# A change to a kernel

A Trainium2 kernel in raw Bass. Each change is traced through the code before it is run; then its result is given, and at the end why.

## The inputs

From the reference program:

~~~python
kernel_name = 'mk_xattn_seq_d2_seqx_r8_9a1179'
~~~

The reference program's inputs, by name, type and shape:

~~~text
x: float32 [4, 256, 256]
ctx_1024: float32 [4, 1601, 128]
mask_BxS2_bk0: bool [4, 1601]
L0_xattn_ln_q_g: float32 [256]
L0_xattn_ln_q_b: float32 [256]
L0_xattn_Wq: float32 [256, 1024]
L0_xattn_Wkv: float32 [128, 2048]
L0_xattn_Wo: float32 [1024, 256]
L0_xattn_attn_gate: float32 [1]
L0_xattn_ln_ff_g: float32 [256]
L0_xattn_ln_ff_b: float32 [256]
L0_xattn_W1: float32 [256, 1024]
L0_xattn_W2: float32 [1024, 256]
L0_xattn_ff_gate: float32 [1]
L1_xattn_W_mem: float32 [256, 128]
L1_xattn_W_gate: float32 [256, 512]
L1_xattn_b_gate: float32 [256]
L1_xattn_norm_w: float32 [256]
~~~

## The kernel

This version passes the check below. Parts that the changes do not touch are left out, as marked.

~~~python
import concourse.bass as bass
from concourse import mybir
from contextlib import ExitStack
F32 = mybir.dt.float32
F32R = mybir.dt.float32r
U8 = mybir.dt.uint8
ACT = mybir.ActivationFunctionType
ALU = mybir.AluOpType
AX = mybir.AxisListType
P = 128
BIG = 2.0 ** 100
RECIPROCAL_PARTS = 4
PAIRS = 8
KEY_GROUPS = 7
SCORE_STEPS = 8
AHEAD = {"S": PAIRS, "M": PAIRS, "N": PAIRS, "R": PAIRS, "K": PAIRS, "L": PAIRS, "A": PAIRS, "D": PAIRS, "E": PAIRS,
         "F": PAIRS, "V": PAIRS // 2, "G": PAIRS // 2, "O": 1, "H": 1, "T": 1, "B": 1, "C": 1, "P": 1, "X": 1, "Z": 1,
         "W": 1, "I": 1}
FULL_EXTRAS = {2: "G.3", 3: "T.1.0 T.1.1 T.1.2", 4: "T.1.3 T.1.4", 5: "W.1", 6: "G.4", 7: "G.5", 9: "O.0 H.0 G.6"}
COLUMN_EXTRAS = {2: "B.1", 3: "X.1", 4: "C.1 Z.1", 5: "P.1.0 P.1.1", 7: "I.1"}
def items(words):
    return [(w[0],) + tuple(int(n) for n in w.split(".")[1:]) for w in words.split()]
def row_phase(j):
    out = []
    for g in range(KEY_GROUPS):
        out += [("S", j, g), ("M", j + 1, g)]
    return out + [("M", j + 1, SCORE_STEPS - 1)]
def full_phase(j):
    units = range(4) if j % 2 == 0 else range(4, KEY_GROUPS)
    n = j // 2 + 1
    out = [("N", j + 1)] + items(FULL_EXTRAS.get(j, ""))
    for c in range(4):
        out += [("K", j + 2, c), ("L", j + 2, c), ("E", j - 1, c)]
        if c < len(units):
            out.append(("V", n, units[c]))
    return out + [("F", j - 1), ("R", j + 1)]
def column_phase(j):
    return items(COLUMN_EXTRAS.get(j, "")) + [("A", j), ("D", j)]
def body_order():
    return [i for j in range(2, PAIRS + 2) for i in row_phase(j) + full_phase(j) + column_phase(j)]
def first_order(body):
    ahead = [i for i in body if i[1] >= AHEAD[i[0]]]
    early = items("X.1 B.1 Z.1 W.1 G.4 T.1.0 T.1.1 T.1.2 T.1.3 T.1.4 C.1 P.1.0 P.1.1")
    return early + [i for i in ahead if i not in early]
def cross_attention_kernel(nc, x, media, media_mask, ln_q_g, ln_q_b, Wq, Wkv, Wo, attn_gate,
                           ln_ff_g, ln_ff_b, W1, W2, ff_gate, W_mem, W_gate, b_gate, norm_w, out):
    BATCH, TOK, DIM = x.shape
    KEYS, MED = media.shape[1:]
    INNER = Wq.shape[1]
    FF = W1.shape[1]
    HD = 64
    QT = TOK // P
    DT = DIM // P
    FT = FF // P
    KT = -(-KEYS // P)
    TAIL = KEYS - (KT - 1) * P
    GROUPS = -(-KT // 2)
    KPAD = KEYS + KEYS % 2
    assert QT == 2 and DT == 2 and MED == P and TOK == 256 and KT % 2 == 1
    CHUNKS = [(0, 402), (402, 802), (802, 1202), (1202, KPAD)]
    NCH = len(CHUNKS)
    HALVES = [(0, 802), (802, KEYS)]
    LN_EPS, RMS_EPS = 1e-5, 1e-6
    Q_SCALE = HD ** -0.5
    L1_SCALE = float(DIM) ** -0.5
    TURN = 3
    TUNITS = -(-KT // TURN)
    assert (INNER // (2 * HD), GROUPS, NCH * QT, TUNITS) == (PAIRS, KEY_GROUPS, SCORE_STEPS, 5)
    ABANKS = 4
    BODY = body_order()
    FIRST = first_order(BODY)
    LAST = [i for i in BODY if i[1] < AHEAD[i[0]]]
    assert sorted(FIRST) == sorted(i for i in BODY if i[1] >= AHEAD[i[0]])
    USES_BANK = "TWGKVRAOM"
    def side_banks():
        table, n = {}, 0
        for item in BODY:
            if item[0] == "M":
                n += n % 2
            if item[0] in USES_BANK:
                table[item] = n % ABANKS
                n += 2 if item[0] == "M" else 1
        return table
    BANK = side_banks()
    def banks_of(item):
        return [BANK[item] + i for i in range(2 if item[0] == "M" else 1)]
    def back(item):
        return (item[0], item[1] - AHEAD[item[0]]) + item[2:]
    def occupants(order, held):
        table, held = {}, dict(held)
        for item in order:
            if item[0] in USES_BANK:
                table[item] = [held[k] for k in banks_of(item) if k in held]
                for k in banks_of(item):
                    held[k] = item
        return table, held
    IN_FIRST, held = occupants(FIRST, {})
    held = {k: back(i) for k, i in held.items()}
    IN_BODY, held_after = occupants(BODY, held)
    assert held == {k: back(i) for k, i in held_after.items()}
    IN_LAST, _ = occupants(LAST, held)
# ... lines 102 to 105 left out
    LANES = 2
    assert BATCH % LANES == 0
    with ExitStack() as ctx:
        phase = ExitStack()
        def sb(name, shape, dt=F32):
            return ctx.enter_context(nc.sbuf_tensor(name, shape, dt))
        def ph(name, shape, dt=F32):
            return phase.enter_context(nc.sbuf_tensor(name, shape, dt))
        def sem(name):
            return ctx.enter_context(nc.semaphore(name))
        ident = sb("ident", [P, P])
        ones = sb("ones", [P, P])
# ... lines 118 to 124 left out
        rstd = sb("rstd", [P, LANES, QT])
        nat0 = sb("nat0", [P, KT, MED])
        wk_hi, wk_lo = ph("wk_hi", [P, INNER], F32R), ph("wk_lo", [P, INNER], F32R)
        wv_hi, wv_lo = ph("wv_hi", [P, INNER], F32R), ph("wv_lo", [P, INNER], F32R)
# ... lines 129 to 135 left out
        mask8 = ph("mask8", [P, BATCH, KEYS], U8)
        inv8 = ph("inv8", [P, KEYS], U8)
        msum = ph("msum", [P, 6])
        qs = ph("qs", [P, 1])
        normrows = ph("normrows", [4 * DT, P])
        identr = ph("identr", [P, P], F32R)
        z = ph("z", [P, QT, DIM])
        zt = ph("zt", [P, DT, TOK])
        ot = ph("ot", [P, PAIRS, TOK])
        v = ph("v", [P, 2, KT, 2 * P])
        ring = ph("ring", [P, GROUPS, 2, 2, TOK])
        raw_kv = ring[:, 0:2, :, :, :].rearrange("p g h i q -> p (g h i q)")
        acc = ph("acc", [P, 2, 2, TOK])
        mx = ph("mx", [P, QT, 2, NCH])
        m4 = ph("m4", [P, QT, 2])
        negl = ph("negl", [P, QT, 2, HD], F32R)
        nm = ph("nm", [P, TOK], F32R)
        od = ph("od", [P, 2 * TOK])
        rec = ph("rec", [P, TOK])
        phase.close()
        w1 = ph("w1", [P, DT, FF])
        raw_wg = ph("raw_wg", [P, DT, 2 * DIM])
        wm = ph("wm", [P, DT, MED])
        bgate = ph("bgate", [1, DIM])
        wg = ph("wg", [P, 2 * DT, DIM])
        wmt = ph("wmt", [MED, DIM])
        w2 = ph("w2", [P, FT, DIM])
        normw = ph("normw", [P, DIM])
        nat1 = ph("nat1", [P, KT, MED])
        nats = [nat0, nat1]
        def lanes(name, shape, dt=F32):
            return [ph(f"{name}{lane}", shape, dt) for lane in range(LANES)]
        mts_hi, mts_lo = lanes("t_mt_hi", [MED, KPAD], F32R), lanes("t_mt_lo", [MED, KPAD], F32R)
        zs = lanes("t_z", [P, QT, DIM])
# ... lines 170 to 173 left out
        p1s = lanes("t_p1", [P, QT, KPAD])
        pts = lanes("t_pt", [P, KT, TOK])
        uts = lanes("t_u", [MED, TOK])
        cxs = lanes("t_cx", [P, QT, DIM])
# ... lines 178 to 186 left out
        l1sum = lanes("t_sum", [P, QT])
        ctx.enter_context(phase)
        psum = ctx.enter_context(nc.psum_tensor("psum", [P, 4096], F32))
        score_set = [psum[:, 1024 * i:1024 * (i + 1)] for i in range(2)]
        aux = [psum[:, 512 * i:512 * (i + 1)] for i in range(4, 8)]
        aux_pair = [psum[:, 1024 * i:1024 * (i + 1)].rearrange("p (h n) -> p h n", h=2) for i in (2, 3)]
        wide = psum[:, 0:1024]
        wide_next = psum[:, 1024:1536]
        lane_psum = [psum[:, 2048 * lane:2048 * (lane + 1)] for lane in range(LANES)]
        lane_bank = [[lane_psum[lane][:, 512 * i:512 * (i + 1)] for i in range(4)] for lane in range(LANES)]
        PER = {"media_in": 32,
               "t_full": TUNITS, "w_full": 1, "g_full": PAIRS // 2, "k_full": NCH * PAIRS, "v_full": GROUPS * PAIRS // 2,
               "m_full": 2 * SCORE_STEPS * PAIRS, "r_full": PAIRS, "s_full": 2 * GROUPS * PAIRS, "ad_full": PAIRS,
               "o_full": 1,
               "k_hi": NCH * PAIRS, "v_in": GROUPS * PAIRS // 2, "q_hi": PAIRS // 2, "zt_in": 1, "nm_in": PAIRS,
               "p_ready": GROUPS * PAIRS, "od_in": PAIRS, "mt_hi": 2,
               "k_lo": NCH * PAIRS, "m_max": SCORE_STEPS * PAIRS, "m4_ready": PAIRS, "negl_ready": PAIRS,
               "q_lo": PAIRS // 2, "mt_in": TUNITS, "rec_ready": RECIPROCAL_PARTS * PAIRS, "ot_ready": PAIRS,
               "x1_ready": 1, "mt_mixed": 2, "mt_lo": 2, "inv_ready": 1, "qs_ready": 1, "var_ready": 1, "z_ready": 1,
               "maskrow_ready": 1, "attention_step": 7,
               "acc_done": GROUPS * PAIRS, "rstd_ready": 1}
        NAMES = list(PER) + """norms_in norms_psum norms_ready kv_in wq_in weights_in consts identity kv_hi kv_split
            gates_ready gate_weights_in wmt_psum wmt_ready late_weights_in x0_in x_in mask0_in tail_step""".split()
        LANE_NAMES = """media_in media_t_psum media_hi media_lo pad_ready var_ready rstd_ready z_ready zt_psum zt_ready
            ff1_psum gelu_ready ff2_psum x2_ready x2t_psum x2t_ready gm_psum gm_hi_ready gm_lo_ready l1_scores
            l1_max l1_exp pt_psum pt_act pt_dve u_psum u_ready ctx_psum ctx_ready ct_psum ct_ready gate_psum
            gate_ready fused_ready square_ready ssq_ready rms_ready out_ready out_stored""".split()
        S = {n: sem("s_" + n) for n in NAMES}
        S.update({(n, lane): sem(f"s_{n}_{lane}") for n in LANE_NAMES for lane in range(LANES)})
        TAIL_STEPS = 7 * LANES
        START = {(n, lane): by for n, by in (("u_psum", 1), ("gate_ready", 1), ("out_stored", 16))
                 for lane in range(LANES)}
        def need(eng, name, b, per, k):
            eng.wait_ge(S[name], b * per + (k + START.get(name, 0)))
        def upto(eng, name, b, k):
            if not isinstance(b, int):
                assert k > 0, (name, k)
                eng.wait_ge(S[name], b * PER[name] + k)
            elif b * PER[name] + k > 0:
                eng.wait_ge(S[name], b * PER[name] + k)
        def emptied(eng, b, item):
            kind, n = item[0], item[1]
            if kind == "K":
                upto(eng, "k_lo", b, n * NCH + item[2] + 1)
            elif kind == "V":
                upto(eng, "v_in", b, n * GROUPS + item[2] + 1)
            elif kind == "M":
                upto(eng, "m_max", b, n * SCORE_STEPS + item[2] + 1)
            elif kind == "T":
                upto(eng, "mt_in", b, n * TUNITS + item[2] + 1)
            elif kind == "R":
                upto(eng, "nm_in", b, n + 1)
            elif kind == "A":
                upto(eng, "od_in", b, n + 1)
            elif kind == "W":
                upto(eng, "zt_in", b, n + 1)
            elif kind == "G":
                upto(eng, "q_lo", b, n + 1)
            elif kind == "O":
                upto(eng, "x1_ready", b, n + 1)
        def split_mm(dst, parts):
            for n, (a, m) in enumerate(parts):
                mm = nc.tensor.matmul(dst, a, m, start=(n == 0), stop=(n == len(parts) - 1))
            return mm
        def rows_of(t):
            return P if t < KT - 1 else TAIL
        def turned(u):
            return u * TURN * P, min((u + 1) * TURN * P, KEYS)
        block = ctx.enter_context(nc.Block())
        @block.sync
        def _(sp):
            for name, value in START.items():
                sp.sem_inc(S[name], value)
            sp.dma_start(xs[:, 0, :, :], x_v[0, :, :, :]).then_inc(S["x0_in"], 16)
            sp.dma_start(mask8[:, 0, :], media_mask[0:1, :].broadcast_to([P, KEYS])).then_inc(S["mask0_in"], 16)
            sp.dma_start(nat0[:, 0:KT - 1, :], media_full[0, :, :, :]).then_inc(S["media_in"], 16)
            sp.dma_start(nat0[0:TAIL, KT - 1, :], media_tail[0, :, :]).then_inc(S["media_in"], 16)
            for i, row in enumerate((ln_q_g, ln_q_b, ln_ff_g, ln_ff_b)):
                sp.dma_start(normrows[i * DT:(i + 1) * DT, :], row.rearrange("(t p) -> t p", p=P))\
# ... lines 266 to 277 left out
            with sp.Fori(0, BATCH - 1) as b:
                upto(sp, "t_full", b, TUNITS)
                sp.dma_start(nat0[:, 0:KT - 1, :], media_full[b + 1, :, :, :]).then_inc(S["media_in"], 16)
                sp.dma_start(nat0[0:TAIL, KT - 1, :], media_tail[b + 1, :, :]).then_inc(S["media_in"], 16)
            upto(sp, "t_full", BATCH - 1, TUNITS)
            upto(sp, "g_full", BATCH - 1, PAIRS // 2)
# ... lines 284 to 297 left out
            with sp.Fori(0, BATCH // LANES) as it:
                for lane in range(LANES):
                    need(sp, ("u_psum", lane), it, 1, 0)
                    sp.dma_start(nats[lane][:, 0:KT - 1, :], media_full[it * LANES + lane, :, :, :])\
                        .then_inc(S["media_in", lane], 16)
                    sp.dma_start(nats[lane][0:TAIL, KT - 1, :], media_tail[it * LANES + lane, :, :])\
                        .then_inc(S["media_in", lane], 16)
                for lane in range(LANES):
                    need(sp, ("out_ready", lane), it, QT, QT)
                    sp.dma_start(out_v[it * LANES + lane, :, :, :], ress[lane][:, :, :]).then_inc(S["out_stored", lane], 16)
            for lane in range(LANES):
                sp.wait_ge(S["out_stored", lane], 16 * (BATCH // LANES) + START["out_stored", lane])
        @block.gpsimd
        def _(pool):
            nc.gpsimd.memset(ident[:, :], 0.0).then_inc(S["identity"], 1)
            pool.wait_ge(S["identity"], 1)
            nc.gpsimd.affine_select(out=ident[:, :], in_=ident[:, :], compare_op=ALU.not_equal, fill=1.0,
                                    base=0, pattern=[[-1, P]], channel_multiplier=1).then_inc(S["identity"], 1)
            nc.gpsimd.memset(mhalf[:, :], -0.5).then_inc(S["identity"], 1)
            pool.wait_ge(S["identity"], 3)
            def reciprocal_root(lane, done):
                nc.gpsimd.tensor_tensor(rstd[:, lane, :], var[:, lane, :], mhalf[:, :], ALU.pow).then_inc(S[done], 1)
            def sums(b, next_batch):
                for j in range(PAIRS):
                    n0 = j * GROUPS
                    upto(pool, "p_ready", b, n0 + 2)
                    if j or isinstance(b, int):
                        upto(pool, "ad_full", b, j)
                    else:
                        pool.wait_ge(S["ad_full"], b * PER["ad_full"])
                    nc.gpsimd.tensor_tensor(acc[:, :, :, :], ring[:, 0, :, :, :], ring[:, 1, :, :, :], ALU.add)\
                        .then_inc(S["acc_done"], 1)
                    for g in range(2, GROUPS - 1):
                        upto(pool, "p_ready", b, n0 + g + 1)
                        upto(pool, "acc_done", b, n0 + g - 1)
                        nc.gpsimd.tensor_tensor(acc[:, :, :, :], acc[:, :, :, :], ring[:, g, :, :, :], ALU.add)\
                            .then_inc(S["acc_done"], 1)
                    upto(pool, "acc_done", b, n0 + GROUPS - 2)
                    nc.gpsimd.tensor_tensor(acc[:, :, 0, :], acc[:, :, 0, :], acc[:, :, 1, :], ALU.add)\
                        .then_inc(S["acc_done"], 1)
                    upto(pool, "p_ready", b, n0 + GROUPS)
                    upto(pool, "acc_done", b, n0 + GROUPS - 1)
                    nc.gpsimd.tensor_tensor(acc[0:TAIL, :, 0, :], acc[0:TAIL, :, 0, :],
                                            ring[0:TAIL, GROUPS - 1, :, 0, :], ALU.add).then_inc(S["acc_done"], 1)
                    if next_batch and j == 3:
                        upto(pool, "var_ready", b, 2)
                        reciprocal_root(0, "rstd_ready")
            upto(pool, "var_ready", 0, 1)
            reciprocal_root(0, "rstd_ready")
            sums(0, True)
            with pool.Fori(1, BATCH - 1) as b:
                sums(b, True)
            sums(BATCH - 1, False)
            with pool.Fori(0, BATCH // LANES) as it:
                for lane in range(LANES):
                    need(pool, ("var_ready", lane), it, 1, 1)
                    reciprocal_root(lane, ("rstd_ready", lane))
                for lane in range(LANES):
                    need(pool, ("ssq_ready", lane), it, 1, 1)
                    reciprocal_root(lane, ("rms_ready", lane))
        @block.scalar
        def _(act):
            def attention(b, order):
                if order is FIRST:
                    act.wait_ge(S["norms_psum"], 1)
                    nc.scalar.copy(norms[:, :, :], score_set[0][:, 0:4 * DT].rearrange("p (a t) -> p a t", a=4))\
                        .then_inc(S["norms_ready"], 1)
                    act.wait_ge(S["norms_ready"], 1)
                for item in order:
                    kind, n = item[0], item[1]
                    if order is FIRST and item == ("T", 1, 0):
                        act.wait_ge(S["kv_in"], 16)
                        nc.scalar.copy(wk_hi[:, :], raw_kv[:, 0:INNER]).then_inc(S["kv_hi"], 1)
                        nc.scalar.copy(wv_hi[:, :], raw_kv[:, INNER:2 * INNER]).then_inc(S["kv_hi"], 1)
                    if kind in USES_BANK:
                        bank = aux[BANK[item]]
                    if kind == "P":
                        c0, c1 = HALVES[item[2]]
                        upto(act, "mt_mixed", b, 2 * n + item[2] + 1)
                        nc.scalar.copy(mt_hi[:, c0:c1], mt[:, c0:c1]).then_inc(S["mt_hi"], 1)
                    elif kind == "W":
                        upto(act, "w_full", b, n + 1)
# ... lines 380 to 383 left out
                    elif kind == "G":
                        upto(act, "g_full", b, n + 1)
                        upto(act, "qs_ready", b, n // (PAIRS // 2) + 1)
                        m = 2 * n % PAIRS
                        nc.scalar.activation(q_hi[:, m:m + 2, :], bank.rearrange("p (a q) -> p a q", a=2),
                                             ACT.Copy, scale=qs[:, 0:1]).then_inc(S["q_hi"], 1)
                    elif kind == "K":
                        c0, c1 = CHUNKS[item[2]]
                        upto(act, "k_full", b, n * NCH + item[2] + 1)
                        nc.scalar.copy(k_hi[:, n % 2, c0:c1], bank[:, 0:c1 - c0]).then_inc(S["k_hi"], 1)
                    elif kind == "V":
                        u = item[2]
                        upto(act, "v_full", b, n * GROUPS + u + 1)
                        r = rows_of(2 * u)
                        w = 2 if 2 * u + 1 < KT else 1
                        nc.scalar.copy(v[0:r, n % 2, 2 * u:2 * u + w, :],
                                       bank[0:r, 0:w * 256].rearrange("p (t n) -> p t n", t=w))\
                            .then_inc(S["v_in"], 1)
                    elif kind == "R":
                        upto(act, "r_full", b, n + 1)
                        nc.scalar.copy(nm[:, :], bank[:, 0:TOK]).then_inc(S["nm_in"], 1)
                    elif kind == "D":
                        upto(act, "ad_full", b, n + 1)
                        upto(act, "ot_ready", b, n)
                        nc.scalar.copy(od[:, :], aux[BANK[("A", n)]]).then_inc(S["od_in"], 1)
                    elif kind == "S":
                        g = item[2]
                        m = n * GROUPS + g
                        upto(act, "s_full", b, 2 * (m + 1))
                        if g < GROUPS - 1:
                            nc.scalar.activation(ring[:, g, :, :, :],
                                                 score_set[m % 2].rearrange("p (h i q) -> p h i q", h=2, i=2),
                                                 ACT.Exp).then_inc(S["p_ready"], 1)
                        else:
                            nc.scalar.activation(ring[0:TAIL, g, :, 0, :],
                                                 score_set[m % 2].rearrange("p (h i q) -> p h i q", h=2, i=2)
                                                 [0:TAIL, :, 0, :], ACT.Exp).then_inc(S["p_ready"], 1)
            attention(-1, FIRST)
            act.wait_ge(S["weights_in"], 16 * 3)
            nc.scalar.activation(gates[:, :], gates[:, :], ACT.Tanh).then_inc(S["gates_ready"], 1)
            with act.Fori(0, BATCH - 1) as b:
                attention(b, BODY)
            attention(BATCH - 1, LAST)
            act.wait_ge(S["wmt_psum"], 1)
            nc.scalar.copy(wg[:, :, :], wide.rearrange("p (f n) -> p f n", f=2 * DT))
            nc.scalar.copy(wmt[:, :], wide_next[:, 0:DIM]).then_inc(S["wmt_ready"], 1)
            act.wait_ge(S["x1_ready"], BATCH)
            with act.Fori(0, BATCH // LANES) as it:
                for lane in range(LANES):
                    for half, (c0, c1) in enumerate(((0, 1024), (1024, KEYS))):
                        need(act, ("media_t_psum", lane), it, 2, half + 1)
                        nc.scalar.copy(mts_hi[lane][:, c0:c1], lane_psum[lane][:, c0:c1])\
                            .then_inc(S["media_hi", lane], 1)
# ... lines 437 to 471 left out
                for lane in range(LANES):
                    need(act, ("u_psum", lane), it, 1, 1)
                    nc.scalar.copy(uts[lane][:, :], lane_bank[lane][3][:, 0:TOK]).then_inc(S["u_ready", lane], 1)
                for lane in range(LANES):
                    need(act, ("ct_psum", lane), it, 1, 1)
# ... lines 477 to 489 left out
        def _(dve):
# ... lines 491 to 500 left out
            def attention(b, order):
                steps[0] = 0
                def step(instruction):
                    steps[0] += 1
                    instruction.then_inc(S["attention_step"], 1)
                    upto(dve, "attention_step", b, PER["attention_step"] + steps[0])
                for item in order:
# ... lines 508 to 542 left out
                    elif kind == "T":
# ... lines 544 to 546 left out
                        nc.vector.scalar_tensor_tensor(mt[:, c0:c1], inv8[:, c0:c1], 0.5, bank[:, 0:c1 - c0],
                                                       ALU.is_lt, ALU.mult).then_inc(S["mt_in"], 1)
                    elif kind == "C":
                        upto(dve, "mt_in", b, (n + 1) * TUNITS)
                        step(nc.vector.reduce_sum(msum[:, 4:5], mt[:, :], axis=AX.X))
                        step(nc.vector.tensor_scalar(msum[:, 5:6], msum[:, 4:5], msum[:, 3:4], None, ALU.mult))
                        for c0, c1 in HALVES:
                            nc.vector.scalar_tensor_tensor(mt[:, c0:c1], inv8[:, c0:c1], msum[:, 5:6], mt[:, c0:c1],
                                                           ALU.mult, ALU.add).then_inc(S["mt_mixed"], 1)
                    elif kind == "P":
                        c0, c1 = HALVES[item[2]]
# ... lines 558 to 567 left out
                    elif kind == "G":
                        upto(dve, "q_hi", b, n + 1)
                        m = 2 * n % PAIRS
                        nc.vector.scalar_tensor_tensor(q_lo[:, m:m + 2, :], bank.rearrange("p (a q) -> p a q", a=2),
                                                       qs[:, 0:1], q_hi[:, m:m + 2, :].bitcast(F32),
                                                       ALU.mult, ALU.subtract).then_inc(S["q_lo"], 1)
                    elif kind == "L":
                        c0, c1 = CHUNKS[item[2]]
                        upto(dve, "k_hi", b, n * NCH + item[2] + 1)
                        nc.vector.tensor_tensor(k_lo[:, n % 2, c0:c1], aux[BANK[("K",) + item[1:]]][:, 0:c1 - c0],
                                                k_hi[:, n % 2, c0:c1].bitcast(F32), ALU.subtract)\
                            .then_inc(S["k_lo"], 1)
                    elif kind == "M":
                        c, t = divmod(item[2], QT)
                        c0, c1 = CHUNKS[c]
                        upto(dve, "m_full", b, 2 * (n * SCORE_STEPS + item[2] + 1))
                        nc.vector.tensor_reduce(mx[:, t, :, c], aux_pair[BANK[item] // 2][:, :, 0:min(c1, KEYS) - c0],
                                                axis=AX.X, op=ALU.max).then_inc(S["m_max"], 1)
                    elif kind == "N":
                        upto(dve, "m_max", b, (n + 1) * SCORE_STEPS)
                        nc.vector.tensor_reduce(m4[:, :, :], mx[:, :, :, :], axis=AX.X, op=ALU.max)\
                            .then_inc(S["m4_ready"], 1)
                        upto(dve, "m4_ready", b, n + 1)
                        if order is FIRST:
                            dve.wait_ge(S["consts"], 2)
                        nc.vector.tensor_scalar(negl[:, :, :, 0:HD // 2],
                                                m4[:, :, :].unsqueeze(3).broadcast_to([P, QT, 2, HD // 2]),
                                                -1.0, None, ALU.mult).then_inc(S["negl_ready"], 1)
                    elif kind == "E":
                        i, w = item[2], TOK // RECIPROCAL_PARTS
                        if i == 0:
                            upto(dve, "od_in", b, n + 1)
                        nc.vector.reciprocal(rec[:, i * w:(i + 1) * w], od[:, TOK + i * w:TOK + (i + 1) * w])\
                            .then_inc(S["rec_ready"], 1)
                    elif kind == "F":
                        upto(dve, "rec_ready", b, (n + 1) * RECIPROCAL_PARTS)
                        if n == PAIRS:
                            upto(dve, "o_full", b, 1)
                        nc.vector.tensor_tensor(ot[:, n % PAIRS, :], od[:, 0:TOK], rec[:, :], ALU.mult)\
                            .then_inc(S["ot_ready"], 1)
                    elif kind == "H":
                        upto(dve, "o_full", b, n + 1)
                        for t in range(QT):
                            last = nc.vector.scalar_tensor_tensor(
                                xs[:, b, t, :], aux[BANK[("O", n)]][:, t * DIM:(t + 1) * DIM], gates[:, 0:1],
                                xs[:, b, t, :], ALU.mult, ALU.add)
                        last.then_inc(S["x1_ready"], 1)
                assert steps[0] in (0, PER["attention_step"]), steps[0]
            attention(-1, FIRST)
            dve.wait_ge(S["x_in"], 32 * (BATCH - 1))
            dve.wait_ge(S["gates_ready"], 1)
# ... lines 619 to 625 left out
            with dve.Fori(0, BATCH // LANES) as it:
                steps[0] = 0
                def step(instruction):
                    steps[0] += 1
                    instruction.then_inc(S["tail_step"], 1)
                    dve.wait_ge(S["tail_step"], it * TAIL_STEPS + steps[0])
# ... lines 632 to 666 left out
                for t in range(QT):
                    for lane in range(LANES):
# ... lines 669 to 672 left out
                        nc.vector.tensor_scalar(l1max[lane][:, t:t + 1], l1top[lane][:, 0:1], l1top[lane][:, 1:2], -1.0,
                                                ALU.max, ALU.mult).then_inc(S["l1_max", lane], 1)
                for lane in range(LANES):
                    for u in range(1, GROUPS, 2):
# ... lines 677 to 688 left out
                for lane in range(LANES):
# ... lines 690 to 692 left out
                    step(nc.vector.tensor_tensor(fused, gate, cxs[lane][:, :, :], ALU.mult))
                    nc.vector.tensor_tensor(fused, fused, x2s[lane][:, :, :], ALU.add).then_inc(S["fused_ready", lane], 1)
                for lane in range(LANES):
                    need(dve, ("square_ready", lane), it, 1, 1)
                    nc.vector.tensor_scalar(var[:, lane, :], l1sum[lane][:, :], 1.0 / DIM, RMS_EPS, ALU.mult, ALU.add)\
                        .then_inc(S["ssq_ready", lane], 1)
                for lane in range(LANES):
# ... lines 700 to 703 left out
                    for t in range(QT):
                        nc.vector.scalar_tensor_tensor(ress[lane][:, t, :], fuseds[lane][:, t, :],
                                                       rstd[:, lane, t:t + 1], normw[:, :],
                                                       ALU.mult, ALU.mult).then_inc(S["out_ready", lane], 1)
            assert steps[0] == TAIL_STEPS, steps[0]
        @block.tensor
        def _(pe):
            mm = nc.tensor.matmul
            HEAD_ROWS = (slice(0, HD), slice(HD, P))
            pe.wait_ge(S["identity"], 3)
            def transpose_tokens(dst, src):
                for t in range(DT):
                    for q in range(QT):
                        last = nc.tensor.transpose(dst[:, t * TOK + q * P:t * TOK + (q + 1) * P],
                                                   src[:, q, t * P:(t + 1) * P], ident[:, :])
                return last
            def attention(b, order):
# ... lines 721 to 725 left out
                for item in order:
# ... lines 727 to 738 left out
                    elif kind == "W":
                        upto(pe, "z_ready", b, n + 1)
                        transpose_tokens(bank, z).then_inc(S["w_full"], 1)
                    elif kind == "G":
                        if order is FIRST and n == PAIRS // 2:
# ... lines 744 to 774 left out
                    elif kind == "M":
# ... lines 776 to 781 left out
                        for h, rows in enumerate(HEAD_ROWS):
                            mm(aux[BANK[item] + h][:, 0:c1 - c0], q_hi[rows, n % PAIRS, t * P:(t + 1) * P],
                               k_hi[rows, n % 2, c0:c1], start=True, stop=True).then_inc(S["m_full"], 1)
                    elif kind == "R":
                        upto(pe, "negl_ready", b, n + 1)
                        for t in range(QT):
                            last = mm(bank[:, t * P:(t + 1) * P], negl[:, t, :, :].rearrange("p h d -> p (h d)"),
                                      identr[:, :], start=True, stop=True)
                        last.then_inc(S["r_full"], 1)
                    elif kind == "S":
                        g = item[2]
# ... lines 793 to 801 left out
                        for i, t in enumerate(tiles):
                            r = rows_of(t)
                            k = slice(t * P, t * P + r)
                            for part in range(4):
                                for h, rows in enumerate(HEAD_ROWS):
# ... lines 807 to 810 left out
                                    c0 = h * 512 + i * TOK
                                    last = mm(score_set[m % 2][0:r, c0:c0 + TOK], keys, against,
                                              start=(part == 0), stop=(part == 3))
                                    if part == 3 and t == tiles[-1]:
                                        last.then_inc(S["s_full"], 1)
                    elif kind == "A":
                        if n % 2 == 0:
                            upto(pe, "v_in", b, (n // 2 + 1) * GROUPS)
                        for t in range(KT):
                            g, i = divmod(t, 2)
                            if i == 0:
                                upto(pe, "p_ready", b, n * GROUPS + g + 1)
                            r = rows_of(t)
                            for h in range(2):
                                d0 = (n % 2) * P + h * HD
                                mm(bank[h * HD:(h + 1) * HD, 0:TOK], v[0:r, (n // 2) % 2, t, d0:d0 + HD],
                                   ring[0:r, g, h, i, :], start=(t == 0), stop=(t == KT - 1))
                    elif kind == "D":
                        if order is LAST and n == PAIRS - 1:
                            pe.wait_ge(S["gate_weights_in"], 16 * 3)
                            for f in range(2 * DT):
                                for t in range(DT):
                                    nc.tensor.transpose(wide[:, f * DIM + t * P:f * DIM + (t + 1) * P],
                                                        raw_wg[:, t, f * P:(f + 1) * P], ident[:, :])
                            for t in range(DT):
                                last = nc.tensor.transpose(wide_next[:, t * P:(t + 1) * P], wm[:, t, :], ident[:, :])
                            last.then_inc(S["wmt_psum"], 1)
                        upto(pe, "acc_done", b, (n + 1) * GROUPS)
                        bank = aux[BANK[("A", n)]]
                        for h in range(2):
                            last = mm(bank[h * HD:(h + 1) * HD, TOK:2 * TOK], ones[:, 0:HD],
                                      acc[:, h, 0, :], start=True, stop=True)
                        last.then_inc(S["ad_full"], 1)
                    elif kind == "O":
                        upto(pe, "ot_ready", b, PAIRS)
                        for t in range(QT):
                            for i in range(PAIRS):
                                last = mm(bank[:, t * DIM:(t + 1) * DIM], ot[:, i, t * P:(t + 1) * P], wo[:, i, :],
                                          start=(i == 0), stop=(i == PAIRS - 1))
                        last.then_inc(S["o_full"], 1)
            attention(-1, FIRST)
            pe.wait_ge(S["weights_in"], 16 * 3)
            with pe.Fori(0, BATCH - 1) as b:
                attention(b, BODY)
            attention(BATCH - 1, LAST)
            pe.wait_ge(S["wmt_ready"], 1)
            pe.wait_ge(S["x1_ready"], BATCH)
            with pe.Fori(0, BATCH // LANES) as it:
                for lane in range(LANES):
                    need(pe, ("gate_ready", lane), it, 1, 0)
                    need(pe, ("media_in", lane), it, 32, 32)
                    for t in range(KT):
                        r = rows_of(t)
                        last = nc.tensor.transpose(lane_psum[lane][:, t * P:t * P + r], nats[lane][0:r, t, :],
# ... lines 865 to 954 left out
_INS = ['x', 'ctx_1024', 'mask_BxS2_bk0', 'L0_xattn_ln_q_g', 'L0_xattn_ln_q_b', 'L0_xattn_Wq', 'L0_xattn_Wkv',
        'L0_xattn_Wo', 'L0_xattn_attn_gate', 'L0_xattn_ln_ff_g', 'L0_xattn_ln_ff_b', 'L0_xattn_W1', 'L0_xattn_W2',
        'L0_xattn_ff_gate', 'L1_xattn_W_mem', 'L1_xattn_W_gate', 'L1_xattn_b_gate', 'L1_xattn_norm_w']
def kernel(**inputs):
# ... lines 959 to 964 left out
    for name in _INS:
        a = _np.ascontiguousarray(inputs[name])
        arrays[f"in_{name}_dram"] = a
        args.append(nc.dram_tensor(f"in_{name}_dram", a.shape, _mybir.dt.from_np(a.dtype), kind="ExternalInput").ap())
    shape = inputs['x'].shape
    args.append(nc.dram_tensor("out_0_dram", shape, _mybir.dt.float32, kind="ExternalOutput").ap())
# ... lines 971 to 974 left out
~~~

## The check

Each version is built for the chip and then run in the instruction-level simulator with its race detector on. The run must end, and the outputs must be finite and agree with the reference within bounds. A version can fail by a data race, a semaphore race, a deadlock, NaN or inf, wrong values, a read of memory that it has not written, or a refusal by the build. The simulator fills memory that was never written with NaN and refuses most reads of bytes that still belong to an earlier tile.

## Change 1, to the kernel above

~~~diff
--- before.py
+++ after.py
@@ -17,7 +17,7 @@
          "F": PAIRS, "V": PAIRS // 2, "G": PAIRS // 2, "O": 1, "H": 1, "T": 1, "B": 1, "C": 1, "P": 1, "X": 1, "Z": 1,
          "W": 1, "I": 1}
 FULL_EXTRAS = {2: "G.3", 3: "T.1.0 T.1.1 T.1.2", 4: "T.1.3 T.1.4", 5: "W.1", 6: "G.4", 7: "G.5", 9: "O.0 H.0 G.6"}
-COLUMN_EXTRAS = {2: "B.1", 3: "X.1", 4: "C.1 Z.1", 5: "P.1.0 P.1.1", 7: "I.1"}
+COLUMN_EXTRAS = {3: "B.1", 4: "X.1", 5: "Z.1 C.1", 6: "P.1.0 P.1.1", 7: "I.1"}
 def items(words):
     return [(w[0],) + tuple(int(n) for n in w.split(".")[1:]) for w in words.split()]
 def row_phase(j):
@@ -35,9 +35,9 @@
             out.append(("V", n, units[c]))
     return out + [("F", j - 1), ("R", j + 1)]
 def column_phase(j):
-    return items(COLUMN_EXTRAS.get(j, "")) + [("A", j), ("D", j)]
+    return items(COLUMN_EXTRAS.get(j, "")) + [("D", j - 1), ("A", j)]
 def body_order():
-    return [i for j in range(2, PAIRS + 2) for i in row_phase(j) + full_phase(j) + column_phase(j)]
+    return [i for j in range(2, PAIRS + 2) for i in row_phase(j) + column_phase(j) + full_phase(j)]
 def first_order(body):
     ahead = [i for i in body if i[1] >= AHEAD[i[0]]]
     early = items("X.1 B.1 Z.1 W.1 G.4 T.1.0 T.1.1 T.1.2 T.1.3 T.1.4 C.1 P.1.0 P.1.1")
@@ -71,7 +71,7 @@
     FIRST = first_order(BODY)
     LAST = [i for i in BODY if i[1] < AHEAD[i[0]]]
     assert sorted(FIRST) == sorted(i for i in BODY if i[1] >= AHEAD[i[0]])
-    USES_BANK = "TWGKVRAOM"
+    USES_BANK = "TWGKVRADOM"
     def side_banks():
         table, n = {}, 0
         for item in BODY:
@@ -145,12 +145,12 @@
         v = ph("v", [P, 2, KT, 2 * P])
         ring = ph("ring", [P, GROUPS, 2, 2, TOK])
         raw_kv = ring[:, 0:2, :, :, :].rearrange("p g h i q -> p (g h i q)")
-        acc = ph("acc", [P, 2, 2, TOK])
+        acc = ph("acc", [P, 2, 2, 2, TOK])
         mx = ph("mx", [P, QT, 2, NCH])
         m4 = ph("m4", [P, QT, 2])
         negl = ph("negl", [P, QT, 2, HD], F32R)
         nm = ph("nm", [P, TOK], F32R)
-        od = ph("od", [P, 2 * TOK])
+        od = ph("od", [P, 2, TOK])
         rec = ph("rec", [P, TOK])
         phase.close()
         w1 = ph("w1", [P, DT, FF])
@@ -196,7 +196,8 @@
         lane_bank = [[lane_psum[lane][:, 512 * i:512 * (i + 1)] for i in range(4)] for lane in range(LANES)]
         PER = {"media_in": 32,
                "t_full": TUNITS, "w_full": 1, "g_full": PAIRS // 2, "k_full": NCH * PAIRS, "v_full": GROUPS * PAIRS // 2,
-               "m_full": 2 * SCORE_STEPS * PAIRS, "r_full": PAIRS, "s_full": 2 * GROUPS * PAIRS, "ad_full": PAIRS,
+               "m_full": 2 * SCORE_STEPS * PAIRS, "r_full": PAIRS, "s_full": 2 * GROUPS * PAIRS, "a_full": PAIRS,
+               "d_full": PAIRS,
                "o_full": 1,
                "k_hi": NCH * PAIRS, "v_in": GROUPS * PAIRS // 2, "q_hi": PAIRS // 2, "zt_in": 1, "nm_in": PAIRS,
                "p_ready": GROUPS * PAIRS, "od_in": PAIRS, "mt_hi": 2,
@@ -238,6 +239,8 @@
                 upto(eng, "nm_in", b, n + 1)
             elif kind == "A":
                 upto(eng, "od_in", b, n + 1)
+            elif kind == "D":
+                upto(eng, "rec_ready", b, (n + 1) * RECIPROCAL_PARTS)
             elif kind == "W":
                 upto(eng, "zt_in", b, n + 1)
             elif kind == "G":
@@ -319,26 +322,25 @@
                 nc.gpsimd.tensor_tensor(rstd[:, lane, :], var[:, lane, :], mhalf[:, :], ALU.pow).then_inc(S[done], 1)
             def sums(b, next_batch):
                 for j in range(PAIRS):
-                    n0 = j * GROUPS
+                    n0, total = j * GROUPS, acc[:, j % 2, :, :, :]
                     upto(pool, "p_ready", b, n0 + 2)
-                    if j or isinstance(b, int):
-                        upto(pool, "ad_full", b, j)
+                    if j > 1 or isinstance(b, int):
+                        upto(pool, "d_full", b, j - 1)
                     else:
-                        pool.wait_ge(S["ad_full"], b * PER["ad_full"])
-                    nc.gpsimd.tensor_tensor(acc[:, :, :, :], ring[:, 0, :, :, :], ring[:, 1, :, :, :], ALU.add)\
+                        pool.wait_ge(S["d_full"], b * PER["d_full"] + (j - 1))
+                    nc.gpsimd.tensor_tensor(total, ring[:, 0, :, :, :], ring[:, 1, :, :, :], ALU.add)\
                         .then_inc(S["acc_done"], 1)
                     for g in range(2, GROUPS - 1):
                         upto(pool, "p_ready", b, n0 + g + 1)
                         upto(pool, "acc_done", b, n0 + g - 1)
-                        nc.gpsimd.tensor_tensor(acc[:, :, :, :], acc[:, :, :, :], ring[:, g, :, :, :], ALU.add)\
-                            .then_inc(S["acc_done"], 1)
+                        nc.gpsimd.tensor_tensor(total, total, ring[:, g, :, :, :], ALU.add).then_inc(S["acc_done"], 1)
+                    upto(pool, "p_ready", b, n0 + GROUPS)
                     upto(pool, "acc_done", b, n0 + GROUPS - 2)
-                    nc.gpsimd.tensor_tensor(acc[:, :, 0, :], acc[:, :, 0, :], acc[:, :, 1, :], ALU.add)\
+                    nc.gpsimd.tensor_tensor(total[0:TAIL, :, 0, :], total[0:TAIL, :, 0, :],
+                                            ring[0:TAIL, GROUPS - 1, :, 0, :], ALU.add).then_inc(S["acc_done"], 1)
+                    upto(pool, "acc_done", b, n0 + GROUPS - 1)
+                    nc.gpsimd.tensor_tensor(total[:, :, 0, :], total[:, :, 0, :], total[:, :, 1, :], ALU.add)\
                         .then_inc(S["acc_done"], 1)
-                    upto(pool, "p_ready", b, n0 + GROUPS)
-                    upto(pool, "acc_done", b, n0 + GROUPS - 1)
-                    nc.gpsimd.tensor_tensor(acc[0:TAIL, :, 0, :], acc[0:TAIL, :, 0, :],
-                                            ring[0:TAIL, GROUPS - 1, :, 0, :], ALU.add).then_inc(S["acc_done"], 1)
                     if next_batch and j == 3:
                         upto(pool, "var_ready", b, 2)
                         reciprocal_root(0, "rstd_ready")
@@ -402,14 +404,15 @@
                     elif kind == "R":
                         upto(act, "r_full", b, n + 1)
                         nc.scalar.copy(nm[:, :], bank[:, 0:TOK]).then_inc(S["nm_in"], 1)
-                    elif kind == "D":
-                        upto(act, "ad_full", b, n + 1)
-                        upto(act, "ot_ready", b, n)
-                        nc.scalar.copy(od[:, :], aux[BANK[("A", n)]]).then_inc(S["od_in"], 1)
+                    elif kind == "A":
+                        upto(act, "a_full", b, n + 1)
+                        upto(act, "ot_ready", b, n - 1)
+                        nc.scalar.copy(od[:, n % 2, :], bank[:, 0:TOK]).then_inc(S["od_in"], 1)
                     elif kind == "S":
                         g = item[2]
                         m = n * GROUPS + g
                         upto(act, "s_full", b, 2 * (m + 1))
+                        upto(act, "acc_done", b, (n - 1) * GROUPS + max(1, min(g, GROUPS - 2)))
                         if g < GROUPS - 1:
                             nc.scalar.activation(ring[:, g, :, :, :],
                                                  score_set[m % 2].rearrange("p (h i q) -> p h i q", h=2, i=2),
@@ -596,14 +599,15 @@
                     elif kind == "E":
                         i, w = item[2], TOK // RECIPROCAL_PARTS
                         if i == 0:
-                            upto(dve, "od_in", b, n + 1)
-                        nc.vector.reciprocal(rec[:, i * w:(i + 1) * w], od[:, TOK + i * w:TOK + (i + 1) * w])\
+                            upto(dve, "d_full", b, n + 1)
+                        nc.vector.reciprocal(rec[:, i * w:(i + 1) * w], aux[BANK[("D", n)]][:, i * w:(i + 1) * w])\
                             .then_inc(S["rec_ready"], 1)
                     elif kind == "F":
                         upto(dve, "rec_ready", b, (n + 1) * RECIPROCAL_PARTS)
+                        upto(dve, "od_in", b, n + 1)
                         if n == PAIRS:
                             upto(dve, "o_full", b, 1)
-                        nc.vector.tensor_tensor(ot[:, n % PAIRS, :], od[:, 0:TOK], rec[:, :], ALU.mult)\
+                        nc.vector.tensor_tensor(ot[:, n % PAIRS, :], od[:, n % 2, :], rec[:, :], ALU.mult)\
                             .then_inc(S["ot_ready"], 1)
                     elif kind == "H":
                         upto(dve, "o_full", b, n + 1)
@@ -823,8 +827,9 @@
                             r = rows_of(t)
                             for h in range(2):
                                 d0 = (n % 2) * P + h * HD
-                                mm(bank[h * HD:(h + 1) * HD, 0:TOK], v[0:r, (n // 2) % 2, t, d0:d0 + HD],
-                                   ring[0:r, g, h, i, :], start=(t == 0), stop=(t == KT - 1))
+                                last = mm(bank[h * HD:(h + 1) * HD, 0:TOK], v[0:r, (n // 2) % 2, t, d0:d0 + HD],
+                                          ring[0:r, g, h, i, :], start=(t == 0), stop=(t == KT - 1))
+                        last.then_inc(S["a_full"], 1)
                     elif kind == "D":
                         if order is LAST and n == PAIRS - 1:
                             pe.wait_ge(S["gate_weights_in"], 16 * 3)
@@ -836,11 +841,10 @@
                                 last = nc.tensor.transpose(wide_next[:, t * P:(t + 1) * P], wm[:, t, :], ident[:, :])
                             last.then_inc(S["wmt_psum"], 1)
                         upto(pe, "acc_done", b, (n + 1) * GROUPS)
-                        bank = aux[BANK[("A", n)]]
                         for h in range(2):
-                            last = mm(bank[h * HD:(h + 1) * HD, TOK:2 * TOK], ones[:, 0:HD],
-                                      acc[:, h, 0, :], start=True, stop=True)
-                        last.then_inc(S["ad_full"], 1)
+                            last = mm(bank[h * HD:(h + 1) * HD, 0:TOK], ones[:, 0:HD],
+                                      acc[:, n % 2, h, 0, :], start=True, stop=True)
+                        last.then_inc(S["d_full"], 1)
                     elif kind == "O":
                         upto(pe, "ot_ready", b, PAIRS)
                         for t in range(QT):
~~~

### Trace

1. Hunks, in order.
 - `COLUMN_EXTRAS` moves B, X, Z, C, P among values of j.
 - `column_phase` becomes `[("D", j - 1), ("A", j)]`, and `body_order` puts it before `full_phase`.
 - `USES_BANK` gains D, so `side_banks` and `occupants` change.
 - `acc` doubles to two slots (4 KiB more per partition). `od` becomes two 256-wide slots of the same size.
 - `ad_full` splits into `a_full` and `d_full`.
 - `emptied` gains D, on `rec_ready`.
 - `sums` uses slot `j % 2`, waits on `d_full`, and swaps the tail add with the fold.
 - ACT: D's copy becomes A's copy, and S gains a wait on `acc_done`.
 - DVE: E reads D's PSUM bank; F reads `od[:, n % 2, :]` and waits on `od_in`.
 - PE: A increments `a_full`; D writes its own bank at columns 0:256 and increments `d_full`.

2. Orders and assertions. D runs n = 1..8 and A runs n = 2..9. FIRST therefore holds D.8, A.8 and A.9, and LAST holds D.1..D.7. E and F(j-1) stay in `full_phase(j)`, now after D(j-1). The last bank users in j = 9 are V, K and R, all ahead items, so `held == ...` is plausible. The split of BODY into FIRST and LAST is by construction. For register b, `ot_ready` with n-1 has n >= 2, so k >= 1 meets `assert k > 0`. S's count (n-1)*7+1 is also positive.

3. Pool slots. Pair j overwrites `acc[:, j % 2]`, last read by D(j-2), whose completion is `d_full` j-1. The code waits on exactly that. For register b with j = 0 or 1 it waits on `b*8 - 1` and `b*8`. For b = 0 the counts -1 and 0 are skipped, rightly, since nothing came before. The fold is now the seventh increment, and D waits on `(n + 1) * GROUPS`, so D reads a finished total. Each accumulate waits for the one before it. Closed.

4. `od` slots. ACT's A(n) writes slot n%2, last read by F(n-2), counted by `ot_ready` n-1; `upto(act, "ot_ready", b, n - 1)` covers it. F(n) waits on `od_in` n+1. PE's A increments `a_full` on its last matmul. Closed.

5. Ring overwritten by S. For PE's reads, ACT's A(n) waits on `a_full` n+1 before S(n+1) is issued. For Pool's reads, the increments of one pair are: 1 for groups 0 and 1, 2 to 5 for groups 2 to 5, 6 for the tail `ring[0:TAIL, GROUPS - 1, ...]`, 7 for the fold. S waits on `max(1, min(g, GROUPS - 2))`, which gives 1, 1, 2, 3, 4, 5 and, for g = 6, min(6, 5) = 5. The tail read of ring group 6 is increment 6. So exp of S(n, 6) may write group 6 without being ordered behind Pool's tail read of pair n-1. Does something else order it? PE's D(n-1) waits for the whole sum, but stands after S(n, 6) in PE's order. F(n-2) covers only pair n-2. No printed wait covers it; PE's own S waits are partly left out. In time the tail read normally ends well before, since a whole full phase and six exps lie between. This is a possible race.

6. Banks of D. Each M rounds n up to even and takes two, so after a row's eight M items n is even; call it e modulo 4. No column extra (B, X, Z, C, P, I) uses a bank. D(j-1) takes e and A(j) takes e+1.
 - For j = 9 the BODY continues O.0 at e+2, G.6 at e+3, K(11,0) at e+4, which is e again: D.8's bank.
 - For j = 8, with no extras: K(10,0) at e+2, V at e+3, K(10,1) at e, D.7's bank.
 - For j = 2, G.3 takes e+2, K(4,0) e+3, and V takes e, D.1's bank.
 So a user of D's bank always arrives early in the full phase.

7. What that user waits for. `emptied` for D is `upto(eng, "rec_ready", b, (n + 1) * RECIPROCAL_PARTS)`, all four E parts. PE's call lies in left-out lines, but the `IN_FIRST`, `IN_BODY` and `IN_LAST` tables give each item its former occupants and `emptied` turns an occupant into a wait. In FIRST at j = 9 with b = -1, K(11,0) finds D.8 in bank e: O.0 is not in FIRST, but bank numbers are fixed from BODY. Its wait is 9*4 - 32 = 4, met by E(8,3).

8. Can E(8,3) be reached? `full_phase` gives `[("K", j + 2, c), ("L", j + 2, c), ("E", j - 1, c)]` for c = 0..3. DVE takes L(11,0), E(8,0), L(11,1), E(8,1), and so on, in program order. L(11,0) waits on `k_hi` 11*4+0+1-32 = 13. That is given by ACT's K(11,0), which waits on `k_full` 13, given by PE's K(11,0). PE's K(11,0) waits on `rec_ready` 4, and E(8,3) stands behind L(11,0) on DVE. The cycle is PE K(11,0) -> DVE E(8,3) -> DVE L(11,0) -> ACT K(11,0) -> PE K(11,0). Each engine's sequencer takes its waits in program order, so nothing breaks it.

9. Would another place dodge it? At j = 8 the same cycle forms with K(10,1): L(10,1) precedes E(7,1..3). At j = 2, V on D's bank blocks PE before K(4,1), and L(4,1) precedes E(1,1..3). The passing order escaped this because A's bank was freed by ACT's copy (`od_in`), and no L that stands in front of that copy waits for a K behind PE's wait. The new release by four E parts, interleaved with L, is what closes the loop.

10. Remaining places. D's matmul writes 256 columns of one bank, and `reciprocal` takes one PSUM input, which is legal on VectorE. The 4 KiB growth of `acc` has no total that can be formed from the printed lines.

11. Weighing. The stall of step 8 is met on every schedule, in the prologue, if PE calls `emptied` on the tables built for it. The missing order on ring group 6 in step 5 arises slightly earlier, at S(9,6), but only as an unordered pair that timing keeps apart. The certain fault ranks first: the forecast is a hang, with a reported data race as the main alternative.

Verdict before the run: it deadlocks (chance of passing: 4 in 100).

### Result

The version failed with a data race.

~~~text
RaceCondition: Single-core race (core 0)
WRITE(ring) without proper synchronization with prior op READ(ring) which is Pool instruction #15, but this WRITE is only synchronized with Pool instructions through #14.
Prior Instruction I-189 :  PL TensorTensor wait:S[s_acc_done]>=5 out=[dt.float32@acc_set:[[2048, 65], [512, 2], [1, 256]]] in=[dt.float32@acc_set:[[2048, 65], [512, 2], [1, 256]], dt.float32@ring_set+6144:[[7168, 65], [512, 2], [1, 256]]] op=AluOpType.add  update:S[s_acc_done]++1
Current Instruction I-918 : ACT Activation wait:S[s_acc_done]>=5 out=[dt.float32@ring_set+6144:[[7168, 65], [512, 2], [1, 256]]] in=[dt.float32@psum_set+1024:[[4096, 65], [512, 2], [1, 256]], 0, 1, 0] func=ActivationFunctionType.Exp  update:S[s_p_ready]++1
~~~

## Trying a fix

Step 5 found it: I-918 is S(9,6), whose count 8*7+5-56 is the printed 5, while I-189, the tail read at ring_set+6144, makes increment 6. The count must follow g. Step 8's loop stands behind it, so the E items move before the extras too.

~~~diff
--- before.py
+++ after.py
@@ -29,7 +29,7 @@
     units = range(4) if j % 2 == 0 else range(4, KEY_GROUPS)
     n = j // 2 + 1
-    out = [("N", j + 1)] + items(FULL_EXTRAS.get(j, ""))
+    out = [("N", j + 1)] + [("E", j - 1, i) for i in range(RECIPROCAL_PARTS)] + items(FULL_EXTRAS.get(j, ""))
     for c in range(4):
-        out += [("K", j + 2, c), ("L", j + 2, c), ("E", j - 1, c)]
+        out += [("K", j + 2, c), ("L", j + 2, c)]
         if c < len(units):
             out.append(("V", n, units[c]))
@@ -413,5 +413,5 @@
                         m = n * GROUPS + g
                         upto(act, "s_full", b, 2 * (m + 1))
-                        upto(act, "acc_done", b, (n - 1) * GROUPS + max(1, min(g, GROUPS - 2)))
+                        upto(act, "acc_done", b, (n - 1) * GROUPS + max(1, g))
                         if g < GROUPS - 1:
                             nc.scalar.activation(ring[:, g, :, :, :],
~~~

Group 6 now waits for increment 6, its last read by Pool. E(j-1) waits only for D(j-1), already passed by PE, so T.1.2, K or V can take D's bank without an L or T in front of the release. Bank numbers stay the same. N's wait on m_max orders the new writes of rec behind F(j-2). The left-out overlay and mask waits, likely tuned to the old order, remain the main risk. Chance of passing: 80 in 100.

The patched version failed with a data race.

~~~text
RaceCondition: Single-core race (core 0)
WRITE(rec) without proper synchronization with prior op READ(rec) which is DVE instruction #737, but this WRITE is only synchronized with DVE instructions through #736.
Prior Instruction I-3023 : DVE TensorTensor wait:S[s_od_in]>=30 out=[dt.float32@ot_set+1280:[[2048, 128], [1, 256]]] in=[dt.float32@od_set+256:[[512, 128], [1, 256]], dt.float32@rec_set:[[256, 128], [1, 256]]] op=AluOpType.mult  update:S[s_ot_ready]++1
Current Instruction I-3025 : DVE Reciprocal wait:S[s_d_full]>=31 out=[dt.float32@rec_set:[[256, 128], [1, 64]]] in=[dt.float32@psum_set+2048:[[4096, 128], [1, 64]]]  update:S[s_rec_ready]++1
~~~

### A second try, on top of the first

The first try passed S(9,6), and its race on ring is gone. Its patch fell short on rec, which the split of the od handoff had left open. The prior I-3023 waits on od_in 30 = 3*8+6, so it is F(5) with b = 3; the current I-3025 waits on d_full 31, so it is E(6,0). Before the change E waited on od_in, and ACT's D waited on ot_ready n, which ordered E(n) behind F(n-1). d_full carries no such order. In BODY, N(j+1) waits on m_max, whose increments come after F(j-2), but LAST drops N(8) and M(8), so nothing covers F(5). E must therefore wait for F(n-1), that is ot_ready n. This one line at part 0 serves all four parts, E(7) in LAST and every other pair.

~~~diff
--- before.py
+++ after.py
@@ -601,4 +601,5 @@
                         if i == 0:
                             upto(dve, "d_full", b, n + 1)
+                            upto(dve, "ot_ready", b, n)
                         nc.vector.reciprocal(rec[:, i * w:(i + 1) * w], aux[BANK[("D", n)]][:, i * w:(i + 1) * w])\
                             .then_inc(S["rec_ready"], 1)
~~~

Count b*8+n is reached exactly when F(n-1) ends, and F(n-1) stands before E(n) on DVE, so the wait adds no cycle. For a register b, n is at least 1, which meets the assertion in upto; in FIRST, E(8,0) gives 0 and skips it. The BODY batches ran past the loop of step 8. What remains is the end of LAST and the tail, where left-out loads and the copy to wg reuse memory under older waits. Chance of passing: 82 in 100.

The patched version passed the check.

The run confirms that the `ring` and `rec` races are gone and that no hang occurs; the patched version was not run on a chip. Both waits cure their faults. Moving E gives up its interleaving with K and L, was not tested alone, and rests on a guess at PE's left-out call of `emptied`. In the first forecast, "N's wait on m_max orders the new writes of rec" is false for LAST at j = 7 and j = 8, which have no N(8) and no N(9).

## Why change 1 failed

The rule comes from the message and the code: a write must be ordered behind the earlier read of the same bytes. Where a release count alone gives that order, it must reach the increment of the last instruction that reads the slot.

The passing kernel was protected because D(n) preceded S(n+1). PE's D waited for all seven sums, and ACT's D copy waited on `ad_full`.

The second fault needs the same rule within one engine. The run did not take DVE's program order alone as the order of a write to `rec` behind its last read, so the patch carries it with a counted wait. Whether a chip would spoil `rec` without that wait is not shown by the run.

The Trainium skill's Architecture page calls unsynced concurrent access a real hazard. On a chip whose Pool lags, ACT could overwrite group 6 during the add (not run).

The trace in hindsight. Step 5 found the exact pair, then weakened it: "In time the tail read normally ends well before". The phase and the exps that lie between make no order with Pool's tail read. ACT is released at count 5, when the tail add may only be starting, and the report concerns missing order.

Step 11 then erred in ranking the hang first while admitting that the race "arises slightly earlier". On ACT, S(9, 6) stands in `row_phase(9)`, ahead of K(11, 0) in `full_phase(9)`, so the race is met before the cycle of step 8 can close.

That cycle recounts correctly: `rec_ready` 4, `k_hi` 13, with L(11, 0) before E(8, 0) on DVE. It would need PE to call `emptied`, and it was never run alone. The patched version does not have it, because `full_phase` emits all four E parts before the extras and before any K or L.

Step 4 closed `od` after following its two slots, but did not follow `rec`, which kept one slot and lost the order that E had through `od_in`. The loss shows only in LAST, where no N(8) or M(8) stands between F(5) and E(6, 0), and no N(9) or M(9) between F(6) and E(7, 0).

To carry over. When a reordered chain of sums becomes the release for a ring buffer, number each increment against the slot it reads and compare every slot's wait, the last one included. When a wait is replaced, list every buffer that it protected, and check the epilogue, where items that gave order by chance are dropped. A missing order that the run must meet before a hang can close outranks that hang in the forecast, whatever the expected timing.
